# A change to a kernel

A Trainium2 kernel in Tile for eight cores. Each change is traced through the code before it is run; then its result is given, and at the end why.

## The inputs

From the reference program:

~~~python
kernel_name = 'mk_prb_d1_jaxref_r4_321df6'
_drawn_inputs = setup_float32
def setup_float32(seed: int=0):
    np.random.seed(seed)
    _w = jnp.asarray
    def _L0_attn_setup():
        import jax, jax.numpy as jnp
        import numpy as np
        NUM_HEADS = 16
        ROPE_BASE = 10000.0
        def _rotate_half(x):
            half = x.shape[-1] // 2
            x1, x2 = (x[..., :half], x[..., half:])
            return jnp.concatenate((-x2, x1), axis=-1)
        def _rope_cos_sin(seq_len, dim, dtype):
            inv_freq = 1.0 / ROPE_BASE ** (jnp.arange(0, dim, 2, dtype=jnp.float32) / dim)
            t = jnp.arange(seq_len, dtype=jnp.float32)
            freqs = jnp.einsum('i,j->ij', t, inv_freq)
            emb = jnp.concatenate((freqs, freqs), axis=-1)
            return (emb.astype(dtype), None)
        key = jax.random.key(0)
        k1, k2, k3 = jax.random.split(key, 3)
        B, S, D = (4, 256, 512)
        return {'hidden_states': jax.random.normal(k1, (B, S, D), dtype=jnp.float32), 'w_qkv': jax.random.normal(k2, (3 * D, D), dtype=jnp.float32) * 0.02, 'b_qkv': jax.random.normal(k3, (3 * D,), dtype=jnp.float32) * 0.02}
    _L0_attn_in = _L0_attn_setup()
    def _L0_ffn_setup():
        import jax, jax.numpy as jnp
        import numpy as np
        GROUP_SIZE = 64
        def ternary_quant(w_fp32, g=GROUP_SIZE):
            w = w_fp32.astype(jnp.bfloat16)
            w_g = w.reshape(-1, g)
            scale = jnp.clip(jnp.mean(jnp.abs(w_g), axis=-1, keepdims=True), 1e-08, None)
            q = jnp.clip(jnp.round(w_g / scale), -1, 1)
            w_hat = (q * scale).reshape(w.shape)
            return w + jax.lax.stop_gradient(w_hat - w)
        def rms_norm(x):
            eps = jnp.finfo(x.dtype).eps.astype(jnp.float32)
            xf = x.astype(jnp.float32)
            inv = jax.lax.rsqrt(jnp.mean(xf * xf, axis=-1, keepdims=True) + eps)
            return (xf * inv).astype(x.dtype)
        key = jax.random.key(0)
        k1, k2, k3 = jax.random.split(key, 3)
        B, S, D = (2, 512, 512)
        H = 4 * D
        x = jax.random.normal(k1, (B, S, D), dtype=jnp.float32).astype(jnp.bfloat16)
        w_gate_up = jax.random.normal(k2, (2 * H, D), dtype=jnp.float32) * 0.02
        w_proj = jax.random.normal(k3, (D, H), dtype=jnp.float32) * 0.02
        return {'x': x, 'w_gate_up': w_gate_up, 'w_proj': w_proj}
    _L0_ffn_in = _L0_ffn_setup()
    _d = {'L0_attn_hidden_states': _L0_attn_in['hidden_states'], 'L0_attn_w_qkv': _L0_attn_in['w_qkv'], 'L0_attn_b_qkv': _L0_attn_in['b_qkv'], 'L0_ffn_w_gate_up': _L0_ffn_in['w_gate_up'], 'L0_ffn_w_proj': _L0_ffn_in['w_proj']}
    _x0 = _d['L0_attn_hidden_states']
    _d['L0_attn_hidden_states'] = jax.random.normal(jax.random.fold_in(jax.random.key(0), 1), (1, 4096, 512), dtype=_x0.dtype)
    del _x0
    return _d
def setup_float32(seed=0):
    import zlib
    import numpy as np
    out = dict(_drawn_inputs(seed))
    spreads = {}
    factors = {'L0_attn_w_qkv': 2.983, 'L0_attn_b_qkv': 3.284}
    for name, (base, spread) in spreads.items():
        noise = np.random.default_rng([zlib.crc32(name.encode()), seed]).standard_normal(out[name].shape)
        drawn = base * np.exp(spread * noise) if base else spread * noise
        out[name] = jnp.asarray(drawn.astype(out[name].dtype))
    for name, factor in factors.items():
        out[name] = (out[name] * factor).astype(out[name].dtype)
    return out
def setup_inputs():
    return {k: jnp.asarray(v).astype(jnp.bfloat16) for k, v in setup_float32(0).items()}
~~~

## The kernel

This version passes the check below. Parts that the changes do not touch are left out, as marked.

~~~python
import math
import numpy as np
import concourse.bass as bass
from concourse import mybir
F32 = mybir.dt.float32
BF = mybir.dt.bfloat16
I32 = mybir.dt.int32
ALU = mybir.AluOpType
ACT = mybir.ActivationFunctionType
AX = mybir.AxisListType
ENG = mybir.EngineType
GROUPS = [list(range(8))]
EIGHT = ("core_a", "core_b", "hbm")
S, D, HD = 4096, 512, 32
SCALE = 1.0 / math.sqrt(HD)
TOP = 86.0
PAIR_LIMIT = (TOP / SCALE) ** 2 * 0.97
VS = 2.0 ** -20
L_LOW, L_HIGH, L_FLOOR = VS * math.exp(-50.0), VS * math.exp(TOP - 0.5), 1e-32
MAGIC = 12582912.0
LN_EPS = 1e-5
RMS_EPS = float(np.finfo(np.float32).eps)
def input_shard_spec():
    return {
        "L0_attn_w_qkv": (EIGHT, None),
        "L0_attn_b_qkv": (EIGHT,),
        "L0_ffn_w_gate_up": (EIGHT, None),
        "L0_ffn_w_proj": (None, EIGHT),
    }
def rope_tables():
    inv = 1.0 / 10000.0 ** (np.arange(0, HD, 2, dtype=np.float32) / HD)
    ang = np.arange(S, dtype=np.float32)[None, :] * inv.astype(np.float32)[:, None]
    cos, sin = np.cos(ang), np.sin(ang)
    c = np.concatenate([cos, cos], 0)
    s = np.concatenate([-sin, sin], 0)
    return np.tile(c, (4, 1)).astype(np.float32), np.tile(s, (4, 1)).astype(np.float32)
def kernel(tc, ins, outs):
# ... lines 38 to 44 left out
    cos_d = nc.inline_tensor(cosn.astype(ml_dtypes.bfloat16), name="rope_cos")
    sin_d = nc.inline_tensor(sinn.astype(ml_dtypes.bfloat16), name="rope_sin")
    id_d = nc.inline_tensor(np.eye(128).astype(ml_dtypes.bfloat16), name="ident")
    bones_d = nc.inline_tensor(np.kron(np.eye(4), np.ones((32, 1))).astype(ml_dtypes.bfloat16), name="bones")
    PSUM = bass.MemoryType.PSUM
    with (
        tc.tile_pool(name="const", bufs=1) as cp,
        tc.tile_pool(name="work", bufs=2) as wk,
        tc.tile_pool(name="pp", bufs=6) as ppool,
        tc.tile_pool(name="psS", bufs=3, space=PSUM) as psS,
        tc.tile_pool(name="psV", bufs=1, space=PSUM) as psV,
        tc.tile_pool(name="psF", bufs=1, space=PSUM) as psF,
        tc.tile_pool(name="scratch", bufs=1, space=bass.MemoryType.DRAM) as dp,
    ):
        xT = [cp.tile([128, 8, 4, 128], BF, name=f"xT{i}") for i in range(4)]
        orecv = [xT[s // 2][:, 4 * (s % 2):4 * (s % 2) + 4].rearrange("p r k t -> p (r k t)").rearrange("p (r f) -> p r f", r=8)
                 for s in range(8)]
        wgu = cp.tile([128, 4, 8, 4, 128], BF, name="wgu")
        wp = cp.tile([128, 8, 2, 512], BF, name="wp")
        frecv = [cp.tile([128, 8, 64], BF, name=f"frecv{i}") for i in range(4)]
        fsend = [cp.tile([128, 8, 64], BF, name=f"fsend{i}") for i in range(4)]
        QK = cp.tile([128, S], BF, name="QK")
        KQ = cp.tile([128, S], BF, name="KQ")
        V = cp.tile([128, 32, 2, 33], BF, name="V")
        hT = cp.tile([128, 16, 512], BF, name="hT")
        xn, gu_raw, gu_q, guT = (hT[:, 4 * a:4 * a + 4, :] for a in range(4))
        mine = cp.tile([128, 4, 4, 128], BF, name="mine")
        xt = cp.tile([128, 4, 512], BF, name="xt")
        attn = cp.tile([128, 8, 256], BF, name="attn")
        qk_d = dp.tile([128, S], BF, name="qk_d")
        wp_raw = cp.tile([128, 4, 256], BF, name="wp_raw")
        wp_q = cp.tile([128, 4, 256], BF, name="wp_q")
        wpT = cp.tile([128, 2, 512], BF, name="wpT")
        ident = cp.tile([128, 128], BF, name="ident")
        bones = cp.tile([128, 4], BF, name="bones")
        wq_raw = cp.tile([128, 512], BF, name="wq_raw")
        wv_raw = cp.tile([64, 512], BF, name="wv_raw")
        wA = cp.tile([128, 4, 128], BF, name="wA")
        wV = cp.tile([128, 4, 64], BF, name="wV")
        bqk = cp.tile([128, 1], BF, name="bqk")
        bcol = cp.tile([128, 1], F32, name="bcol")
        bv = cp.tile([128, 64], BF, name="bv")
        bvs = cp.tile([128, 64], F32, name="bvs")
        mhalf = cp.tile([128, 4], F32, name="mhalf")
        cmask = cp.tile([128, 2, 128], F32, name="cmask")
        onesrow = cp.tile([1, 128], BF, name="onesrow")
        ones32 = cp.tile([128, 128], F32, name="ones32")
        ssacc = cp.tile([128, 512], F32, name="ssacc")
        rr = cp.tile([128, 4], F32, name="rr")
        rstd = cp.tile([128, 4], F32, name="rstd")
        kp = cp.tile([1, 2], F32, name="kp")
        run = cp.tile([1, 1], F32, name="run")
        lall = cp.tile([128, 64], F32, name="lall")
        gfin = cp.tile([128, 1], F32, name="gfin")
        cnt = cp.tile([128, 1], I32, name="cnt")
        order = tc.manual_schedule()
        order.__enter__()
        pid = nc.sync.partition_id()
        nc.gpsimd.memset(mhalf[:], -0.5)
        x4 = x[0].rearrange("(i t) c -> t i c", i=4)
        nc.sync.dma_start(out=xt[:, 0, :], in_=x4[bass.ds(pid * 128, 128), 0, :])
        nc.sync.dma_start(out=xt[:, 1:4, :], in_=x4[bass.ds(pid * 128, 128), 1:4, :])
        nc.scalar.dma_start(out=ident[:], in_=id_d[:, :])
        wsrc = wqkv[:, :].rearrange("(h t d) c -> t h d c", h=2, t=3)
# ... lines 109 to 111 left out
        cs = [None] * 8
        def load_cs(j):
            cs[j] = wk.tile([128, 2, 512], BF, name="cs", bufs=4)
            nc.sync.dma_start(out=cs[j][:, 0, :], in_=cos_d[:, 512 * j:512 * j + 512])
            nc.sync.dma_start(out=cs[j][:, 1, :], in_=sin_d[:, 512 * j:512 * j + 512])
        with nc.allow_non_contiguous_dma(reason="bias columns"):
            bsrc = bqkv[:].rearrange("(h t d) -> t h d", h=2, t=3)
            for t in range(2):
                nc.gpsimd.dma_start(out=bqk[64 * t:64 * t + 64, :], in_=bsrc[t].unsqueeze(2))
            nc.gpsimd.dma_start(out=bv[:].rearrange("p (h d) -> p h d", h=2), in_=bsrc[2].partition_broadcast(128))
        nc.sync.dma_start(out=gu_raw[:], in_=wgu_in[:, :].rearrange("(m p) c -> p m c", p=128))
        load_cs(0)
        load_cs(1)
        nc.sync.dma_start(out=bones[:], in_=bones_d[:, :])
        nc.sync.dma_start(out=wp_raw[:], in_=wp_in[:, :].rearrange("(m p) c -> p m c", p=128))
        load_cs(2)
        load_cs(3)
        warm = cp.tile([1, 1], F32, name="warm")
        nc.vector.memset(warm[:], 0.0)
        nc.scalar.activation(warm[:], warm[:], ACT.Exp)
        nc.vector.memset(onesrow[:], 1.0)
        nc.vector.memset(ones32[:], 1.0)
        nc.vector.memset(kp[:], 0.0)
        nc.vector.memset(run[:], 0.0)
        nc.vector.memset(gfin[:], 1.0)
        coll = tc.collective(
            replica_groups=GROUPS, sems=21,
            shared_outs=[*(t[:] for t in xT), wgu[:], wp[:], *(t[:] for t in frecv)])
        with coll as cc:
            def gather(sem, dst, src, dst_tile):
                inc = cc.remote_dma_broadcast_einops(dst, src, remote_sem=cc.sems[sem], repeat="R p f -> S p R f")
                cc.wait_inc(cc.sems[sem], inc, acquire=[dst_tile])
            tq = psS.tile([128, 4, 128], BF, name="tq", tag="S")
            for kd in range(4):
                nc.tensor.transpose(tq[:, kd, :], wq_raw[:, 128 * kd:128 * kd + 128], ident[:])
            tv = psS.tile([128, 4, 64], BF, name="tv", tag="S")
            for kd in range(4):
# ... lines 149 to 152 left out
            def ln_stats(i):
                st = wk.tile([128, 6], F32, name="st")
                mv = wk.tile([128, 2], F32, name="mv", bufs=4)
                nc.vector.bn_stats(st[:], xt[:, i, :])
                nc.vector.bn_aggr(mv[:], st[:])
                nc.vector.tensor_scalar(mv[:, 1:2], mv[:, 1:2], LN_EPS, None, op0=ALU.add)
                nc.gpsimd.tensor_tensor(rstd[:, i:i + 1], mv[:, 1:2], mhalf[:, 0:1], op=ALU.pow)
                mvs.append(mv)
            def ln_apply(i):
                nc.vector.tensor_scalar(xn[:, i, :], xt[:, i, :], mvs[i][:, 0:1], rstd[:, i:i + 1],
                                        op0=ALU.subtract, op1=ALU.mult)
                tp = psS.tile([128, 4, 128], BF, name="tp", tag="S")
                for kd in range(4):
                    nc.tensor.transpose(tp[:, kd, :], xn[:, i, 128 * kd:128 * kd + 128], ident[:])
                nc.scalar.copy(mine[:, i, :, :], tp[:])
            def send_x(i):
                gather(i, xT[i][:].rearrange("p r k t -> p r (k t)"), mine[:, i, :, :].rearrange("p k t -> p (k t)"), xT[i][:])
            quant = {}
            def quant_a(key, raw, qt, n):
                g = n // 64
                src = raw.rearrange("p (g e) -> p g e", e=64)
                sc = cp.tile([128, g], F32, name=f"sc{key}")
                scb = cp.tile([128, g], BF, name=f"scb{key}")
                inv = cp.tile([128, g], F32, name=f"inv{key}")
                nc.vector.tensor_reduce(sc[:], src, axis=AX.X, op=ALU.add, apply_absolute_value=True)
                nc.vector.tensor_scalar(scb[:], sc[:], 1.0 / 64, 1e-8, op0=ALU.mult, op1=ALU.max)
                nc.vector.reciprocal(inv[:], scb[:])
                q = qt.rearrange("p (g e) -> p g e", e=64)
                nc.gpsimd.tensor_tensor(q, src, inv[:].unsqueeze(2).to_broadcast([128, g, 64]), op=ALU.mult)
                quant[key] = (qt, q, scb, g)
            def quant_b(key):
                qt, q, scb, g = quant[key]
                nc.vector.tensor_scalar(qt, qt, MAGIC, MAGIC, op0=ALU.add, op1=ALU.subtract)
                nc.vector.tensor_scalar(qt, qt, 1.0, -1.0, op0=ALU.min, op1=ALU.max)
                nc.gpsimd.tensor_tensor(q, q, scb[:].unsqueeze(2).to_broadcast([128, g, 64]), op=ALU.mult)
            def gu_send(m):
                tw = psF.tile([128, 4, 128], BF, name="tw", tag="F")
                for kd in range(4):
                    nc.tensor.transpose(tw[:, kd, :], gu_q[:, m, 128 * kd:128 * kd + 128], ident[:])
                dst = guT[:, m, :].rearrange("p (k t) -> p k t", k=4)
                nc.scalar.copy(dst, tw[:])
                gather(4 + m, wgu[:, m].rearrange("p r k t -> p r (k t)"), guT[:, m, :], wgu[:, m])
            def wp_send():
                for hb in range(2):
                    tw = psF.tile([128, 4, 128], BF, name="tw", tag="F")
                    for m in range(4):
                        nc.tensor.transpose(tw[:, m, :], wp_q[:, m, 128 * hb:128 * hb + 128], ident[:])
                    nc.vector.tensor_copy(wpT[:, hb, :], tw[:].rearrange("p m t -> p (m t)"))
                gather(8, wp[:].rearrange("p r k t -> p r (k t)"), wpT[:].rearrange("p k t -> p (k t)"), wp[:])
            raws, qbs, sqs, mxs = {}, {}, {}, {}
            def qk_mm(j, pool, tag):
                i, r0 = j // 2, 4 * (j % 2)
                ps = pool.tile([128, 512], F32, name="ps", tag=tag)
                for kd in range(4):
                    nc.tensor.matmul(ps[:], wA[:, kd, :], xT[i][:, r0:r0 + 4, kd, :], start=kd == 0, stop=kd == 3)
                qb = wk.tile([128, 512], BF, name="qb", bufs=3)
                sq = wk.tile([128, 512], BF, name="sq")
                if j < 2:
                    nc.scalar.activation(qb[:], ps[:], ACT.Identity, bias=bcol[:, 0:1])
                    nc.scalar.activation(sq[:], ps[:], ACT.Square, bias=bcol[:, 0:1])
                else:
                    nc.vector.tensor_scalar(qb[:], ps[:], bcol[:, 0:1], None, op0=ALU.add)
                    nc.gpsimd.tensor_tensor(sq[:], qb[:], qb[:], op=ALU.mult)
                qbs[j], sqs[j] = qb, sq
            def rope(j, between=()):
                between = list(between)
                def fill():
                    if between:
                        between.pop(0)()
                qb = qbs[j]
                sh = wk.tile([128, 512], BF, name="sh")
                t1 = wk.tile([128, 512], BF, name="t1")
                if j % 2 == 0:
                    raws[j // 2] = wk.tile([128, 1024], BF, name="raw")
                raw = raws[j // 2][:, 512 * (j % 2):512 * (j % 2) + 512]
                nc.gpsimd.tensor_tensor(t1[:], qb[:], cs[j][:, 0, :], op=ALU.mult)
                nc.vector.stream_shuffle(sh[:], qb[:], [(a + 16) % 32 for a in range(32)])
                fill()
                nc.vector.tensor_tensor(sh[:], sh[:], cs[j][:, 1, :], op=ALU.mult)
                fill()
                nc.vector.tensor_tensor(raw, t1[:], sh[:], op=ALU.add)
                while between:
                    fill()
                if j + 4 < 8:
                    load_cs(j + 4)
                nc.sync.dma_start(out=qk_d[:, 512 * j:512 * j + 512], in_=raw)
            def swap(sl, eng=None):
                if eng is nc.scalar:
                    nc.scalar.copy(KQ[0:64, sl], QK[64:128, sl])
                    nc.scalar.copy(KQ[64:128, sl], QK[0:64, sl])
                else:
                    nc.vector.tensor_copy(KQ[0:64, sl], QK[64:128, sl])
                    nc.vector.tensor_copy(KQ[64:128, sl], QK[0:64, sl])
            def v_chunk(i, pool, tag):
                ps = pool.tile([128, 8, 64], F32, name="ps", tag=tag)
                for r in range(8):
                    for kd in range(4):
                        nc.tensor.matmul(ps[:, r, :], xT[i][:, r, kd, :], wV[:, kd, :], start=kd == 0, stop=kd == 3)
                nc.vector.tensor_tensor(
                    V[:, 8 * i:8 * i + 8, :, 0:32], ps[:].rearrange("p r (h d) -> p r h d", h=2),
                    bvs[:].rearrange("p (h d) -> p h d", h=2).unsqueeze(1).to_broadcast([128, 8, 2, 32]), op=ALU.add)
            gates = {}
            def norm1(j):
                ps = psF.tile([4, 512], F32, name="ps", tag="F")
                nc.tensor.matmul(ps[:], bones[:], sqs[j][:], start=True, stop=True)
                if j % 2 == 0:
                    mxs[j // 2] = wk.tile([4, 2, 4], BF, name="mx")
                nc.vector.tensor_reduce(mxs[j // 2][:, j % 2, :], ps[:].rearrange("p (b t) -> p b t", b=4), axis=AX.X, op=ALU.max)
            def norm2_ops(i):
                ps = psF.tile([1, 4, 8], F32, name="ps", tag="F")
                q = wk.tile([1, 2, 8], F32, name="row")
                k1, k2, k3, k4 = (wk.tile([1, 2, 9], F32, name=f"kp{a}") for a in range(4))
                pr = wk.tile([1, 2, 8], F32, name="pr")
                rm = wk.tile([1, 1], F32, name="rm")
                gt = wk.tile([1, 1], BF, name="gt")
                gates[i] = gt
                def shift(dst, src, n):
                    def f():
                        nc.vector.tensor_copy(dst[:, :, 0:n], src[:, :, 0:n])
                        nc.vector.tensor_tensor(dst[:, :, n:9], src[:, :, n:9], src[:, :, 0:9 - n], op=ALU.max)
                    return f
                def start():
                    for g in range(4):
                        nc.tensor.matmul(ps[:, g, :], ident[0:4, g:g + 1], mxs[i][:].rearrange("p c b -> p (c b)"), start=True, stop=True)
                    nc.vector.tensor_copy(k1[:, :, 1:9], ps[:, 2:4, :])
                    nc.vector.tensor_copy(k1[:, :, 0], kp[:])
                    nc.vector.tensor_copy(q[:], ps[:, 0:2, :])
                def last():
                    nc.vector.tensor_copy(kp[:], k1[:, :, 8])
                    nc.vector.tensor_tensor(run[:], run[:], rm[:], op=ALU.max)
                    nc.vector.tensor_scalar(gt[:], run[:], PAIR_LIMIT, None, op0=ALU.is_le)
                def prod():
                    nc.vector.tensor_tensor(pr[:], q[:], k1[:, :, 0:8], op=ALU.mult)
                    nc.vector.tensor_reduce(rm[:], pr[:].rearrange("p h b -> p (h b)"), axis=AX.X, op=ALU.max)
                return [start, shift(k2, k1, 1), shift(k3, k2, 2), shift(k4, k3, 4), shift(k1, k4, 8), prod, last]
            def norm2(i):
                for f in norm2_ops(i):
                    f()
            gbs = {}
            def norm3(i):
                ps = psF.tile([128, 1], F32, name="ps", tag="F")
                nc.tensor.matmul(ps[:], onesrow[:], gates[i][:], start=True, stop=True)
                gb = wk.tile([128, 1], F32, name="gb")
                nc.vector.tensor_copy(gb[:], ps[:])
                gbs[i] = gb
            def gate_qk(i, c0, c1, eng=None):
                sl = slice(1024 * i + c0, 1024 * i + c1)
                nc.vector.tensor_scalar(QK[:, sl], raws[i][:, c0:c1], gbs[i][:], None, op0=ALU.mult)
                swap(sl, eng)
            gates_m1 = {}
            def ffn_gate(k):
                m, r = k // 4, k % 4
                ps = psF.tile([128, 512], F32, name="ps", tag="F")
                for kd in range(4):
                    nc.tensor.matmul(ps[:], wgu[:, m, r, kd, :], mine[:, :, kd, :], start=kd == 0, stop=kd == 3)
                gc = wk.tile([128, 512], F32, name="gc")
                nc.vector.tensor_copy(gc[:], ps[:])
                gates_m1[k] = gc
            def ffn_act(k):
                gc = gates_m1[k]
                th = wk.tile([128, 512], F32, name="th")
                nc.scalar.activation(th[:], gc[:], ACT.Tanh, scale=0.5)
                m1 = wk.tile([128, 512], F32, name="m1")
                nc.vector.scalar_tensor_tensor(m1[:], th[:], 1.0, gc[:], op0=ALU.add, op1=ALU.mult)
                gates_m1[k] = m1
            def ffn_up(k):
                m, r = k // 4, k % 4
                hi = 4 * r + m
                ps = psF.tile([128, 512], F32, name="ps", tag="F")
                for kd in range(4):
                    nc.tensor.matmul(ps[:], wgu[:, m, 4 + r, kd, :], mine[:, :, kd, :], start=kd == 0, stop=kd == 3)
                nc.vector.scalar_tensor_tensor(hT[:, hi, :], gates_m1[k][:], 0.5, ps[:], op0=ALU.mult, op1=ALU.mult)
                if k == 0:
                    nc.gpsimd.tensor_tensor(ssacc[:], hT[:, hi, :], hT[:, hi, :], op=ALU.mult)
                else:
                    hsq = wk.tile([128, 512], F32, name="hsq")
                    nc.gpsimd.tensor_tensor(hsq[:], hT[:, hi, :], hT[:, hi, :], op=ALU.mult)
                    nc.gpsimd.tensor_tensor(ssacc[:], ssacc[:], hsq[:], op=ALU.add)
            def ffn_ss():
                ps = psF.tile([128, 4], F32, name="ps", tag="F")
                for tt in range(4):
                    nc.tensor.matmul(ps[:, tt:tt + 1], ssacc[:, 128 * tt:128 * tt + 128], ones32[:, 0:1], start=True, stop=True)
                ssm = wk.tile([128, 4], F32, name="ssm")
                nc.vector.tensor_scalar(ssm[:], ps[:], 1.0 / 2048, RMS_EPS, op0=ALU.mult, op1=ALU.add)
                nc.gpsimd.tensor_tensor(rr[:], ssm[:], mhalf[:], op=ALU.pow)
            proj_ps = {}
            def ffn_proj(tt, part):
                if part == 0:
                    proj_ps[tt] = psF.tile([128, 512], F32, name="ps", tag="F")
                ps = proj_ps[tt]
                for m in range(4 * part, 4 * part + 4):
                    nc.tensor.matmul(ps[:], hT[:, m, 128 * tt:128 * tt + 128], wp[:, m // 2, m % 2, :], start=m == 0, stop=m == 15)
                if part == 3:
                    nc.vector.scalar_tensor_tensor(fsend[tt][:], ps[:].rearrange("p (s f) -> p s f", s=8), rr[:, tt:tt + 1],
                                                   xt[:, tt, :].rearrange("p (s f) -> p s f", s=8), op0=ALU.mult, op1=ALU.add)
                    inc = cc.remote_dma_broadcast_einops(frecv[tt][:], fsend[tt][:], remote_sem=cc.sems[9 + tt], rearrange="R p S f -> S p R f")
                    cc.wait_inc(cc.sems[9 + tt], inc, acquire=[frecv[tt][:]])
# ... lines 350 to 356 left out
            def segs(u):
                s, kind, kb = u
                if kind in ("full", "A"):
                    return [(kb, 0, 0)]
                if kind == "B":
                    return [(kb, 1, 0), (kb + 2, 3, 384)]
                return [(kb, 2, 0)]
            def scores(ns, after_first=None):
                tiles = {}
                for n in ns:
                    u = units[n]
                    s = u[0]
                    g = 64 * (n % 2)
                    kt, qt = (KQ, QK) if g == 0 else (QK, KQ)
                    ps = psS.tile([128, 2, 512], F32, name="sc", tag="S")
                    tiles[n] = ps
                    for h in range(2):
                        p0 = g + 32 * h
                        for kb, qb, col in segs(u):
                            w = 128 * (4 - qb)
                            nc.tensor.matmul(ps[:, h, col:col + w], kt[p0:p0 + 32, 128 * kb:128 * kb + 128],
                                             qt[p0:p0 + 32, 512 * s + 128 * qb:512 * s + 512],
                                             start=True, stop=True, tile_position=(p0, 0))
                for n in ns:
                    u = units[n]
                    ps = tiles[n]
                    if u[1] != "full":
                        for kb, qb, col in segs(u):
                            blk = ps[:, :, col:col + 128]
                            nc.vector.scalar_tensor_tensor(blk, blk, TOP / SCALE, cmask[:], op0=ALU.min, op1=ALU.add)
                    P = ppool.tile([128, 2, 512], BF, name="P")
                    w = 256 if u[1] == "C" else 512
                    nc.scalar.activation(P[:, :, 0:w], ps[:, :, 0:w], ACT.Exp, scale=SCALE)
                    probs[n] = P
                    if after_first is not None:
                        after_first()
                        after_first = None
            acc = {}
            def pv(n):
                u = units[n]
                s = u[0]
                P = probs.pop(n)
                first = s not in acc
                if first:
                    acc[s] = psV.tile([128, 4, 2, 33], F32, name="acc")
                a = acc[s]
                done = n == last[s]
                for kb, qb0, col in segs(u):
                    for h in range(2):
                        for qb in range(qb0, 4):
                            c = col + 128 * (qb - qb0)
                            nc.tensor.matmul(a[:, qb, h, :], P[:, h, c:c + 128], V[:, kb, h, :],
                                             start=first, stop=(done and h == 1 and qb == 3), skip_group_check=True)
                            first = False
                if s == 7 and u[1] == "C":
                    nc.vector.tensor_copy(lall[:, 56:64].rearrange("p (q h) -> p q h", q=4), a[:, :, :, 32])
                if done:
                    av = wk.tile([128, 4, 2, 33], F32, name="av")
                    nc.vector.tensor_copy(av[:], a[:])
                    l = av[:, :, :, 32]
                    if s < 7:
                        nc.vector.tensor_copy(lall[:, 8 * s:8 * s + 8].rearrange("p (q h) -> p q h", q=4), l)
                    rl = wk.tile([128, 4, 2, 1], F32, name="rl")
                    nc.vector.tensor_scalar(rl[:, :, :, 0], l, L_FLOOR, None, op0=ALU.max)
                    nc.vector.reciprocal(rl[:], rl[:])
                    if s == 7:
                        nc.vector.tensor_scalar(rl[:], rl[:], gfin[:], None, op0=ALU.mult)
                    nc.vector.tensor_tensor(attn[:, s, :].rearrange("p (q h d) -> p q h d", q=4, h=2), av[:, :, :, 0:32],
                                            rl[:].to_broadcast([128, 4, 2, 32]), op=ALU.mult)
            def flag():
                lm = wk.tile([128, 2], F32, name="lm")
# ... lines 428 to 431 left out
                nv = wk.tile([1, 1], F32, name="nv")
                nc.vector.tensor_scalar(nv[:], run[:], PAIR_LIMIT, None, op0=ALU.is_gt)
                ps = psF.tile([128, 1], F32, name="ps", tag="F")
# ... lines 435 to 439 left out
            def safe_path():
# ... lines 441 to 444 left out
                P = flat[:, 8192:12288]
                PT = flat[:, 12288:16384].rearrange("p (k t) -> p k t", k=32)
# ... lines 447 to 451 left out
                qidx = wk.tile([128, 4], F32, name="qidx", bufs=1)
# ... lines 453 to 455 left out
                with tc.For_i(0, 32, 1) as qb:
                    for h in range(2):
                        p0 = 32 * h
                        for c in range(4):
                            ps = psS.tile([128, 2, 512], F32, name="sc", tag="S")
# ... lines 461 to 466 left out
                        mxr = wk.tile([128, 1], F32, name="mxr")
# ... lines 468 to 470 left out
                        for c in range(4):
                            tp = psS.tile([128, 8, 128], BF, name="tp", tag="S")
# ... lines 473 to 475 left out
                        o = psF.tile([128, 33], F32, name="o", tag="F")
                        for k in range(32):
                            nc.tensor.matmul(o[:], PT[:, k, :], V[:, k, h, :], start=k == 0, stop=k == 31)
                        rl = wk.tile([128, 1], F32, name="rlf")
                        nc.vector.reciprocal(rl[:], o[:, 32:33])
                        nc.vector.tensor_scalar(av_[:, bass.ds(qb * 64 + p0, 32)], o[:, 0:32], rl[:], None, op0=ALU.mult)
                    nc.vector.tensor_scalar(qidx[:], qidx[:], 128.0, None, op0=ALU.add)
                nc.vector.tensor_tensor(frecv[3][:, 4:8, :], frecv[3][:, 4:8, :], attn[:, 7, :].rearrange("p (q f) -> p q f", q=4), op=ALU.add)
            def finish(s):
                i, r0 = s // 2, 4 * (s % 2)
                fin = wk.tile([128, 256], BF, name="fin", bufs=5)
                nc.vector.tensor_tensor(fin[:].rearrange("p (q f) -> p q f", q=4), attn[:, s, :].rearrange("p (q f) -> p q f", q=4),
                                        frecv[i][:, r0:r0 + 4, :], op=ALU.add)
                gather(12 + 1 + s, orecv[s], fin[:], orecv[s])
            def store(s):
                with nc.allow_non_contiguous_dma(reason="128-byte runs"):
                    for qb in range(4):
                        r = 512 * s + 128 * qb
                        nc.sync.dma_start(out=out[0, r:r + 128, :].rearrange("p (r f) -> p r f", r=8),
                                          in_=orecv[s][:, :, 64 * qb:64 * qb + 64])
            scratch = psS.tile([128, 512], F32, name="scratch", tag="S")
            ln_stats(0)
            ln_stats(1)
            ln_apply(0)
            ln_stats(2)
            ln_apply(1)
            ln_stats(3)
            ln_apply(2)
            send_x(0)
            ln_apply(3)
            send_x(1)
            nc.vector.tensor_copy(bcol[:], bqk[:])
            nc.vector.tensor_scalar(bvs[:], bv[:], VS, None, op0=ALU.mult)
            def qa_(m):
                quant_a(f"g{m}", gu_raw[:, m, :], gu_q[:, m, :], 512)
            qa_(0)
            send_x(2)
            qa_(1)
            send_x(3)
            quant_b("g0")
            qa_(2)
            quant_b("g1")
            qa_(3)
            gu_send(0)
            quant_b("g2")
            gu_send(1)
            quant_b("g3")
            gu_send(2)
            for _ in range(8):
                nc.tensor.matmul(scratch[:], ident[:], mine[:, 0, :, :], start=True, stop=True)
            nc.gpsimd.memset(V[:, :, :, 32:33], VS)
            nc.gpsimd.memset(cmask[:], 0.0)
            nc.gpsimd.affine_select(out=cmask[:], in_=cmask[:], pattern=[[0, 2], [1, 128]], compare_op=ALU.is_ge,
                                    fill=-1.0e5, base=0, channel_multiplier=-1)
            qk_mm(0, psS, "S")
            qk_mm(1, psS, "S")
            norm1(0)
            norm1(1)
            rope(0)
            rope(1, norm2_ops(0))
            norm3(0)
            gate_qk(0, 0, 512)
            v_chunk(0, psS, "S")
            scores([0, 1])
            gate_qk(0, 512, 1024)
            scores([2])
            gu_send(3)
            pv(0)
            pv(1)
            main = {}
            aux = {}
            seq = []
            def do_qk(j):
                def f():
                    qk_mm(j, psF, "F")
                    rope(j)
                return ("qk", j, f)
            for tok in (["q2", "q3", "v1"] + ["f"] * 3 + ["q4", "q5", "v2"] + ["f"] * 7 + ["q6", "q7", "v3"] + ["f"] * 6 + ["ss"]
                        + ["p0", "p1", "p2", "p3"]):
                if tok[0] == "q":
                    seq.append(do_qk(int(tok[1])))
                elif tok[0] == "v":
                    seq.append(("v", int(tok[1]), lambda i=int(tok[1]): v_chunk(i, psF, "F")))
                elif tok == "f":
                    k = sum(1 for e in seq if e[0] == "gate")
                    seq.append(("gate", k, lambda k=k: ffn_gate(k)))
                    seq.append(("up", k, lambda k=k: ffn_up(k)))
                elif tok == "ss":
                    seq.append(("ss", 0, ffn_ss))
                else:
                    for part in range(4):
                        seq.append(("p", 0, lambda tt=int(tok[1]), part=part: ffn_proj(tt, part)))
            first_b = 0
            for a, (kind, j, f) in enumerate(seq):
                b = first_b + a
                main[b] = (kind, j, f)
                if kind == "qk" and j % 2:
                    i = j // 2
                    late = 0 if j == 3 else 1
                    aux.setdefault(b + late, []).append(lambda j=j: norm1(j - 1))
                    aux.setdefault(b + 1 + late, []).append(lambda j=j: norm1(j))
                    aux.setdefault(b + 2 + late, []).append(lambda i=i: norm2(i))
                    aux.setdefault(b + (2 if j == 3 else 4), []).append(lambda i=i: norm3(i))
                    aux.setdefault(b + (2 if j == 3 else 4), []).append(lambda i=i: gate_qk(i, 0, 512))
                    aux.setdefault(b + (2 if j == 3 else 4), []).append(lambda i=i: gate_qk(i, 512, 1024))
            aux.setdefault(6, []).append(lambda: quant_a("p", wp_raw[:].rearrange("p m c -> p (m c)"), wp_q[:].rearrange("p m c -> p (m c)"), 1024))
            aux.setdefault(9, []).append(lambda: quant_b("p"))
            aux.setdefault(12, []).append(wp_send)
            end_main = first_b + len(seq)
            main[0][2]()
            pairs = [[2 * a + 1, 2 * a + 2] for a in range(1, (n_units + 1) // 2)]
            pairs = [[n for n in p if n < n_units] for p in pairs]
            queue = [2]
            checked = False
            sent = 0
            stored = 0
            pend_act = None
            flag_b = None
            for b, ns in enumerate(pairs, start=1):
                if pend_act is not None:
                    scores(ns, lambda k=pend_act: ffn_act(k))
                    pend_act = None
                else:
                    scores(ns)
                for f in aux.get(b, []):
                    f()
                for n in queue:
# ... lines 603 to 634 left out
~~~

## The check

Each version is built for the chip and then run in the instruction-level simulator with its race detector on. The run must end, and the outputs must be finite and agree with the reference within bounds. A version can fail by a data race, a semaphore race, a deadlock, NaN or inf, wrong values, a read of memory that it has not written, or a refusal by the build. The simulator fills memory that was never written with NaN and refuses most reads of bytes that still belong to an earlier tile. Tile gives a tile its slot at its first write; tiles of one tag take their slots in the order in which the code first writes them, while other ready work may be reordered; a deadlock over slots is found when the kernel is built. The race detector takes semaphore waits and drains, with what follows from them, as order. Queue order serves between TensorE's matmuls and transposes, except in the row-tile case below; on another engine it does not order a compute instruction's write after an earlier compute instruction's read, whatever the distance. It also counts as data races, when nothing orders them, two engines on one PSUM bank and 32-partition quadrant, reads included; two matmuls from different row tiles of one tiling mode into one bank and quadrant; and two Pool instructions in which different Q7 cores both read or both write the same 16 partitions, the cores being counted from each operand's start partition. A wait on an engine's compute instruction covers its earlier compute instructions. Most reads of SBUF or PSUM bytes last written under another tensor's name are refused, padding included.

## Change 1, to the kernel above

~~~diff
--- before.py
+++ after.py
@@ -83,8 +83,8 @@
         wV = cp.tile([128, 4, 64], BF, name="wV")
         bqk = cp.tile([128, 1], BF, name="bqk")
         bcol = cp.tile([128, 1], F32, name="bcol")
-        bv = cp.tile([128, 64], BF, name="bv")
-        bvs = cp.tile([128, 64], F32, name="bvs")
+        bv = cp.tile([1, 64], BF, name="bv")
+        bvrow = cp.tile([1, 512], BF, name="bvrow")
         mhalf = cp.tile([128, 4], F32, name="mhalf")
         cmask = cp.tile([128, 2, 128], F32, name="cmask")
         onesrow = cp.tile([1, 128], BF, name="onesrow")
@@ -109,23 +109,21 @@
         for t in range(2):
             nc.scalar.dma_start(out=wq_raw[64 * t:64 * t + 64, :], in_=wsrc[t])
         nc.scalar.dma_start(out=wv_raw[:], in_=wsrc[2])
-        cs = [None] * 8
-        def load_cs(j):
-            cs[j] = wk.tile([128, 2, 512], BF, name="cs", bufs=4)
-            nc.sync.dma_start(out=cs[j][:, 0, :], in_=cos_d[:, 512 * j:512 * j + 512])
-            nc.sync.dma_start(out=cs[j][:, 1, :], in_=sin_d[:, 512 * j:512 * j + 512])
+        cs = [None] * 4
+        def load_cs(i):
+            cs[i] = wk.tile([128, 2, 1024], BF, name="cs")
+            nc.sync.dma_start(out=cs[i][:, 0, :], in_=cos_d[:, 1024 * i:1024 * i + 1024])
+            nc.sync.dma_start(out=cs[i][:, 1, :], in_=sin_d[:, 1024 * i:1024 * i + 1024])
         with nc.allow_non_contiguous_dma(reason="bias columns"):
             bsrc = bqkv[:].rearrange("(h t d) -> t h d", h=2, t=3)
             for t in range(2):
                 nc.gpsimd.dma_start(out=bqk[64 * t:64 * t + 64, :], in_=bsrc[t].unsqueeze(2))
-            nc.gpsimd.dma_start(out=bv[:].rearrange("p (h d) -> p h d", h=2), in_=bsrc[2].partition_broadcast(128))
+            nc.gpsimd.dma_start(out=bv[:].rearrange("p (h d) -> p h d", h=2), in_=bsrc[2].unsqueeze(0))
         nc.sync.dma_start(out=gu_raw[:], in_=wgu_in[:, :].rearrange("(m p) c -> p m c", p=128))
         load_cs(0)
         load_cs(1)
         nc.sync.dma_start(out=bones[:], in_=bones_d[:, :])
         nc.sync.dma_start(out=wp_raw[:], in_=wp_in[:, :].rearrange("(m p) c -> p m c", p=128))
-        load_cs(2)
-        load_cs(3)
         warm = cp.tile([1, 1], F32, name="warm")
         nc.vector.memset(warm[:], 0.0)
         nc.scalar.activation(warm[:], warm[:], ACT.Exp)
@@ -199,62 +197,60 @@
                         nc.tensor.transpose(tw[:, m, :], wp_q[:, m, 128 * hb:128 * hb + 128], ident[:])
                     nc.vector.tensor_copy(wpT[:, hb, :], tw[:].rearrange("p m t -> p (m t)"))
                 gather(8, wp[:].rearrange("p r k t -> p r (k t)"), wpT[:].rearrange("p k t -> p (k t)"), wp[:])
-            raws, qbs, sqs, mxs = {}, {}, {}, {}
-            def qk_mm(j, pool, tag):
+            raws, qbs, sqs, mxs, shs, t1s, qks = {}, {}, {}, {}, {}, {}, {}
+            def qk_mm(j, pool, tag, on_act=False):
                 i, r0 = j // 2, 4 * (j % 2)
+                if j % 2 == 0:
+                    qbs[i] = wk.tile([128, 1024], BF, name="qb")
+                    sqs[i] = wk.tile([128, 1024], BF, name="sq", bufs=1)
+                    shs[i] = wk.tile([128, 1024], BF, name="sh", bufs=1)
+                    t1s[i] = wk.tile([128, 1024], BF, name="t1", bufs=1)
+                    raws[i] = wk.tile([128, 1024], BF, name="raw")
+                c = slice(512 * (j % 2), 512 * (j % 2) + 512)
                 ps = pool.tile([128, 512], F32, name="ps", tag=tag)
                 for kd in range(4):
                     nc.tensor.matmul(ps[:], wA[:, kd, :], xT[i][:, r0:r0 + 4, kd, :], start=kd == 0, stop=kd == 3)
-                qb = wk.tile([128, 512], BF, name="qb", bufs=3)
-                sq = wk.tile([128, 512], BF, name="sq")
-                if j < 2:
-                    nc.scalar.activation(qb[:], ps[:], ACT.Identity, bias=bcol[:, 0:1])
-                    nc.scalar.activation(sq[:], ps[:], ACT.Square, bias=bcol[:, 0:1])
+                if on_act:
+                    nc.scalar.activation(qbs[i][:, c], ps[:], ACT.Identity, bias=bcol[:, 0:1])
+                    nc.scalar.activation(sqs[i][:, c], ps[:], ACT.Square, bias=bcol[:, 0:1])
                 else:
-                    nc.vector.tensor_scalar(qb[:], ps[:], bcol[:, 0:1], None, op0=ALU.add)
-                    nc.gpsimd.tensor_tensor(sq[:], qb[:], qb[:], op=ALU.mult)
-                qbs[j], sqs[j] = qb, sq
-            def rope(j, between=()):
-                between = list(between)
-                def fill():
-                    if between:
-                        between.pop(0)()
-                qb = qbs[j]
-                sh = wk.tile([128, 512], BF, name="sh")
-                t1 = wk.tile([128, 512], BF, name="t1")
-                if j % 2 == 0:
-                    raws[j // 2] = wk.tile([128, 1024], BF, name="raw")
-                raw = raws[j // 2][:, 512 * (j % 2):512 * (j % 2) + 512]
-                nc.gpsimd.tensor_tensor(t1[:], qb[:], cs[j][:, 0, :], op=ALU.mult)
-                nc.vector.stream_shuffle(sh[:], qb[:], [(a + 16) % 32 for a in range(32)])
-                fill()
-                nc.vector.tensor_tensor(sh[:], sh[:], cs[j][:, 1, :], op=ALU.mult)
-                fill()
-                nc.vector.tensor_tensor(raw, t1[:], sh[:], op=ALU.add)
-                while between:
-                    fill()
-                if j + 4 < 8:
-                    load_cs(j + 4)
-                nc.sync.dma_start(out=qk_d[:, 512 * j:512 * j + 512], in_=raw)
-            def swap(sl, eng=None):
+                    nc.vector.tensor_scalar(qbs[i][:, c], ps[:], bcol[:, 0:1], None, op0=ALU.add)
+            def square(i, c0, c1):
+                nc.gpsimd.tensor_tensor(sqs[i][:, c0:c1], qbs[i][:, c0:c1], qbs[i][:, c0:c1], op=ALU.mult)
+            def rope_cos(i, c0, c1, eng):
+                eng.tensor_tensor(t1s[i][:, c0:c1], qbs[i][:, c0:c1], cs[i][:, 0, c0:c1], op=ALU.mult)
+            def rope_sh(i, c0, c1):
+                nc.vector.stream_shuffle(shs[i][:, c0:c1], qbs[i][:, c0:c1], [(a + 16) % 32 for a in range(32)])
+            def rope_sin(i, c0, c1):
+                nc.vector.tensor_tensor(shs[i][:, c0:c1], shs[i][:, c0:c1], cs[i][:, 1, c0:c1], op=ALU.mult)
+            def rope_add(i, c0, c1):
+                nc.vector.tensor_tensor(raws[i][:, c0:c1], t1s[i][:, c0:c1], shs[i][:, c0:c1], op=ALU.add)
+                if c1 == 1024:
+                    if i + 2 < 4:
+                        load_cs(i + 2)
+                    nc.sync.dma_start(out=qk_d[:, 1024 * i:1024 * i + 1024], in_=raws[i][:])
+            def swap(sl, eng):
                 if eng is nc.scalar:
                     nc.scalar.copy(KQ[0:64, sl], QK[64:128, sl])
                     nc.scalar.copy(KQ[64:128, sl], QK[0:64, sl])
                 else:
-                    nc.vector.tensor_copy(KQ[0:64, sl], QK[64:128, sl])
-                    nc.vector.tensor_copy(KQ[64:128, sl], QK[0:64, sl])
-            def v_chunk(i, pool, tag):
+                    eng.tensor_copy(KQ[0:64, sl], QK[64:128, sl])
+                    eng.tensor_copy(KQ[64:128, sl], QK[0:64, sl])
+            def v_chunk(i, pool, tag, on_act=False):
                 ps = pool.tile([128, 8, 64], F32, name="ps", tag=tag)
+                nc.tensor.matmul(ps[:].rearrange("p r f -> p (r f)"), onesrow[:], bvrow[:], start=True, stop=False, skip_group_check=True)
                 for r in range(8):
                     for kd in range(4):
-                        nc.tensor.matmul(ps[:, r, :], xT[i][:, r, kd, :], wV[:, kd, :], start=kd == 0, stop=kd == 3)
-                nc.vector.tensor_tensor(
-                    V[:, 8 * i:8 * i + 8, :, 0:32], ps[:].rearrange("p r (h d) -> p r h d", h=2),
-                    bvs[:].rearrange("p (h d) -> p h d", h=2).unsqueeze(1).to_broadcast([128, 8, 2, 32]), op=ALU.add)
+                        nc.tensor.matmul(ps[:, r, :], xT[i][:, r, kd, :], wV[:, kd, :], start=False, stop=kd == 3, skip_group_check=True)
+                dst, src = V[:, 8 * i:8 * i + 8, :, 0:32], ps[:].rearrange("p r (h d) -> p r h d", h=2)
+                if on_act:
+                    nc.scalar.copy(dst, src)
+                else:
+                    nc.vector.tensor_copy(dst, src)
             gates = {}
             def norm1(j):
                 ps = psF.tile([4, 512], F32, name="ps", tag="F")
-                nc.tensor.matmul(ps[:], bones[:], sqs[j][:], start=True, stop=True)
+                nc.tensor.matmul(ps[:], bones[:], sqs[j // 2][:, 512 * (j % 2):512 * (j % 2) + 512], start=True, stop=True)
                 if j % 2 == 0:
                     mxs[j // 2] = wk.tile([4, 2, 4], BF, name="mx")
                 nc.vector.tensor_reduce(mxs[j // 2][:, j % 2, :], ps[:].rearrange("p (b t) -> p b t", b=4), axis=AX.X, op=ALU.max)
@@ -295,7 +291,7 @@
                 gb = wk.tile([128, 1], F32, name="gb")
                 nc.vector.tensor_copy(gb[:], ps[:])
                 gbs[i] = gb
-            def gate_qk(i, c0, c1, eng=None):
+            def gate_qk(i, c0, c1, eng):
                 sl = slice(1024 * i + c0, 1024 * i + c1)
                 nc.vector.tensor_scalar(QK[:, sl], raws[i][:, c0:c1], gbs[i][:], None, op0=ALU.mult)
                 swap(sl, eng)
@@ -312,7 +308,7 @@
                 gc = gates_m1[k]
                 th = wk.tile([128, 512], F32, name="th")
                 nc.scalar.activation(th[:], gc[:], ACT.Tanh, scale=0.5)
-                m1 = wk.tile([128, 512], F32, name="m1")
+                m1 = th
                 nc.vector.scalar_tensor_tensor(m1[:], th[:], 1.0, gc[:], op0=ALU.add, op1=ALU.mult)
                 gates_m1[k] = m1
             def ffn_up(k):
@@ -494,66 +490,110 @@
                         nc.sync.dma_start(out=out[0, r:r + 128, :].rearrange("p (r f) -> p r f", r=8),
                                           in_=orecv[s][:, :, 64 * qb:64 * qb + 64])
             scratch = psS.tile([128, 512], F32, name="scratch", tag="S")
+            def qa_(m):
+                quant_a(f"g{m}", gu_raw[:, m, :], gu_q[:, m, :], 512)
             ln_stats(0)
+            ln_apply(0)
             ln_stats(1)
-            ln_apply(0)
+            send_x(0)
             ln_stats(2)
             ln_apply(1)
+            send_x(1)
             ln_stats(3)
             ln_apply(2)
-            send_x(0)
+            nc.vector.tensor_copy(bcol[:], bqk[:])
+            nc.vector.tensor_scalar(bvrow[:].rearrange("p (r f) -> p r f", r=8), bv[:].unsqueeze(1).to_broadcast([1, 8, 64]), VS, None, op0=ALU.mult)
             ln_apply(3)
-            send_x(1)
-            nc.vector.tensor_copy(bcol[:], bqk[:])
-            nc.vector.tensor_scalar(bvs[:], bv[:], VS, None, op0=ALU.mult)
-            def qa_(m):
-                quant_a(f"g{m}", gu_raw[:, m, :], gu_q[:, m, :], 512)
-            qa_(0)
             send_x(2)
-            qa_(1)
-            send_x(3)
-            quant_b("g0")
-            qa_(2)
-            quant_b("g1")
-            qa_(3)
-            gu_send(0)
-            quant_b("g2")
-            gu_send(1)
-            quant_b("g3")
-            gu_send(2)
             for _ in range(8):
                 nc.tensor.matmul(scratch[:], ident[:], mine[:, 0, :, :], start=True, stop=True)
+            send_x(3)
             nc.gpsimd.memset(V[:, :, :, 32:33], VS)
             nc.gpsimd.memset(cmask[:], 0.0)
             nc.gpsimd.affine_select(out=cmask[:], in_=cmask[:], pattern=[[0, 2], [1, 128]], compare_op=ALU.is_ge,
                                     fill=-1.0e5, base=0, channel_multiplier=-1)
-            qk_mm(0, psS, "S")
-            qk_mm(1, psS, "S")
+            qa_(0)
+            qk_mm(0, psS, "S", True)
+            qk_mm(1, psS, "S", True)
+            rope_cos(0, 0, 512, nc.gpsimd)
             norm1(0)
             norm1(1)
-            rope(0)
-            rope(1, norm2_ops(0))
+            v_chunk(0, psS, "S", True)
+            rope_sh(0, 0, 512)
+            rope_sh(0, 512, 1024)
+            quant_b("g0")
+            rope_sin(0, 0, 512)
+            rope_cos(0, 512, 1024, nc.gpsimd)
+            rope_sin(0, 512, 1024)
+            rope_add(0, 0, 512)
+            ops = norm2_ops(0)
+            for f in ops[:2]:
+                f()
+            rope_add(0, 512, 1024)
+            for f in ops[2:]:
+                f()
+            gu_send(0)
             norm3(0)
-            gate_qk(0, 0, 512)
-            v_chunk(0, psS, "S")
+            gate_qk(0, 0, 512, nc.vector)
             scores([0, 1])
-            gate_qk(0, 512, 1024)
+            gate_qk(0, 512, 1024, nc.vector)
+            qk_mm(2, psF, "F")
             scores([2])
-            gu_send(3)
+            square(1, 0, 512)
+            qk_mm(3, psF, "F")
+            rope_sh(1, 0, 512)
+            rope_cos(1, 0, 512, nc.vector)
+            square(1, 512, 1024)
+            rope_sh(1, 512, 1024)
+            rope_cos(1, 512, 1024, nc.vector)
+            qa_(1)
+            norm1(2)
             pv(0)
             pv(1)
+            def step1():
+                v_chunk(1, psF, "F")
+                quant_b("g1")
+                rope_sin(1, 0, 1024)
+                qa_(2)
+            def step2():
+                rope_add(1, 0, 1024)
+                norm1(3)
+                quant_b("g2")
+                norm2(1)
+            def step3():
+                norm3(1)
+                gate_qk(1, 0, 512, nc.vector)
+                gate_qk(1, 512, 1024, nc.gpsimd)
+                gu_send(1)
+                qa_(3)
+            def step4():
+                quant_b("g3")
+                gu_send(2)
             main = {}
             aux = {}
             seq = []
-            def do_qk(j):
-                def f():
-                    qk_mm(j, psF, "F")
-                    rope(j)
-                return ("qk", j, f)
-            for tok in (["q2", "q3", "v1"] + ["f"] * 3 + ["q4", "q5", "v2"] + ["f"] * 7 + ["q6", "q7", "v3"] + ["f"] * 6 + ["ss"]
+            def qk_pair(i, part):
+                if part == 0:
+                    qk_mm(2 * i, psF, "F")
+                    square(i, 0, 512)
+                else:
+                    qk_mm(2 * i + 1, psF, "F")
+                    square(i, 512, 1024)
+                    rope_sh(i, 0, 1024)
+                    rope_cos(i, 0, 1024, nc.vector)
+            def gate_pair(i):
+                norm3(i)
+                gate_qk(i, 0, 1024, nc.gpsimd)
+            aux[1] = [step1]
+            aux[2] = [step2]
+            aux[3] = [step3]
+            aux[4] = [step4]
+            aux[5] = [lambda: gu_send(3)]
+            for tok in (["f"] * 5 + ["q4", "q5", "v2"] + ["f"] * 7 + ["q6", "q7", "v3"] + ["f"] * 4 + ["ss"]
                         + ["p0", "p1", "p2", "p3"]):
                 if tok[0] == "q":
-                    seq.append(do_qk(int(tok[1])))
+                    j = int(tok[1])
+                    seq.append(("qk", j, lambda j=j: qk_pair(j // 2, j % 2)))
                 elif tok[0] == "v":
                     seq.append(("v", int(tok[1]), lambda i=int(tok[1]): v_chunk(i, psF, "F")))
                 elif tok == "f":
@@ -565,24 +605,22 @@
                 else:
                     for part in range(4):
                         seq.append(("p", 0, lambda tt=int(tok[1]), part=part: ffn_proj(tt, part)))
-            first_b = 0
+            first_b = 3
             for a, (kind, j, f) in enumerate(seq):
                 b = first_b + a
                 main[b] = (kind, j, f)
                 if kind == "qk" and j % 2:
                     i = j // 2
-                    late = 0 if j == 3 else 1
-                    aux.setdefault(b + late, []).append(lambda j=j: norm1(j - 1))
-                    aux.setdefault(b + 1 + late, []).append(lambda j=j: norm1(j))
-                    aux.setdefault(b + 2 + late, []).append(lambda i=i: norm2(i))
-                    aux.setdefault(b + (2 if j == 3 else 4), []).append(lambda i=i: norm3(i))
-                    aux.setdefault(b + (2 if j == 3 else 4), []).append(lambda i=i: gate_qk(i, 0, 512))
-                    aux.setdefault(b + (2 if j == 3 else 4), []).append(lambda i=i: gate_qk(i, 512, 1024))
-            aux.setdefault(6, []).append(lambda: quant_a("p", wp_raw[:].rearrange("p m c -> p (m c)"), wp_q[:].rearrange("p m c -> p (m c)"), 1024))
-            aux.setdefault(9, []).append(lambda: quant_b("p"))
-            aux.setdefault(12, []).append(wp_send)
+                    aux.setdefault(b + 1, []).append(lambda i=i: rope_sin(i, 0, 1024))
+                    aux.setdefault(b + 1, []).append(lambda j=j: norm1(j - 1))
+                    aux.setdefault(b + 2, []).append(lambda i=i: rope_add(i, 0, 1024))
+                    aux.setdefault(b + 2, []).append(lambda j=j: norm1(j))
+                    aux.setdefault(b + 3, []).append(lambda i=i: norm2(i))
+                    aux.setdefault(b + 4, []).append(lambda i=i: gate_pair(i))
+            aux.setdefault(7, []).append(lambda: quant_a("p", wp_raw[:].rearrange("p m c -> p (m c)"), wp_q[:].rearrange("p m c -> p (m c)"), 1024))
+            aux.setdefault(10, []).append(lambda: quant_b("p"))
+            aux.setdefault(13, []).append(wp_send)
             end_main = first_b + len(seq)
-            main[0][2]()
             pairs = [[2 * a + 1, 2 * a + 2] for a in range(1, (n_units + 1) // 2)]
             pairs = [[n for n in p if n < n_units] for p in pairs]
             queue = [2]
~~~

### Trace

1. The hunks, in order.
 - Constants: `bv` becomes [1,64], `bvs` goes, `bvrow` [1,512] BF arrives.
 - `cs`: four tiles of [128,2,1024], two slots; `bv` is loaded into one partition.
 - `qk_mm` allocates 1024-column `qb` (2 slots), `sq`, `sh`, `t1` (1 slot each), `raw` (2).
 - `rope` is split into `rope_cos`, `rope_sh`, `rope_sin`, `rope_add`; `square` is separate.
 - `swap` takes any engine; `v_chunk` adds the bias by a K=1 matmul.
 - `norm1` slices `sqs`; `gate_qk` requires an engine; `m1 = th`.
 - The prologue is reordered; `step1` to `step4` and `gate_pair` are added; `first_b = 3`; the aux indices move.

2. Space. Per partition: `cs` 4×2 KiB to 2×4 KiB, level; `qb` 3 to 4 KiB; `sq`, `sh` and `t1` level; `bvs` 256 B becomes 1 KiB of `bvrow`; tag `m1` gives back 2×2 KiB. The net is a reduction. PSUM tags keep their sizes: S 3×2 banks, acc 1, F 1.

3. Is the bias matmul right? `onesrow` [1,128] is the stationary operand and `bvrow` [1,512] the moving one, so every row receives `bvrow`. It is written as (r f) with f = (h d), the layout of `ps`. Scaling a bf16 by 2^-20 is exact. The Trainium skill's PSUM page says a first_mm matmul clears the bank's written bits over the quadrants it writes and sets those of its columns. Here it covers all 512 columns and four quadrants. The 32 later matmuls with `start=False` therefore add to it. The bytes are written by the DMA to `bv`, then by VectorE to `bvrow`, before `v_chunk(0)`. The arithmetic holds.

4. Do single slots lock up? `cs[2]` reuses `cs[0]`'s slot. `load_cs(2)` runs in `rope_add(0, 512, 1024)`, after both cos and both sin products of pair 0. `sqs[1]` is first written by `square(1, 0, 512)`, after `norm1(0)` and `norm1(1)`. `shs[1]` and `t1s[1]` are first written after both `rope_add(0, ...)` calls. `raws[2]` is written after both `gate_qk(0, ...)` calls. F tiles follow one another with readers issued in the same order: `gu_send(0)`, `norm3(0)`, `qk_mm(2)`, `qk_mm(3)`, `norm1(2)`. No cycle appears.

5. `m1 = th`: `scalar_tensor_tensor` reads and writes the same addresses element for element, after the ScalarE Tanh through a tracked dependency. Closed.

6. Does hT's overlay survive? `ffn_up(1)` writes `hT[:, 4]`, which is `gu_raw[:, 0]`, at b=6; its reader `qa_(0)` is in the prologue. `ffn_up(2)` writes `hT[:, 8]`, which is `gu_q[:, 0]`, after `gu_send(0)`. Gate k=4 (m=1) comes at b=11, after `gu_send(1)` at b=3; `gu_send(2)` and `gu_send(3)` are at b=4 and 5. The f tokens number 5+7+4=16, as before. Closed.

7. What does the swap on Pool do? `step3`, at b=3, calls `gate_qk(1, 512, 1024, nc.gpsimd)`, issuing
 `eng.tensor_copy(KQ[0:64, sl], QK[64:128, sl])` and `eng.tensor_copy(KQ[64:128, sl], QK[0:64, sl])`.
 Counting cores from each operand's start: in the first copy core 0 reads partitions 64 to 79 and writes 0 to 15. In the second it reads 0 to 15 and writes 64 to 79. Every full-height Pool instruction uses core 4 for 64 to 79.
 The Trainium skill's GPSIMD page says consecutive Pool instructions are no barrier between Q7 cores and asks for a wait on the producer's completion semaphore between them.

8. Is there such a wait before the copies? The Pool instruction ahead of them is `nc.gpsimd.tensor_tensor(q, q, scb[:]...)` of `quant_b("g2")` in `step2`; its core 4 reads and writes 64 to 79. The copies wait for VectorE's write of `QK`. VectorE's work after that multiply is `norm2(1)`, the copy of `gb` and the gating, none of which reads `gu_q[:, 2]`. Its consumer is `gu_send(2)` in `step4`, later. PE's `norm3(1)` matmul also precedes that transpose. No printed chain from the multiply reaches the copies.

9. And after them? `qa_(3)` closes `step3` with `nc.gpsimd.tensor_tensor(q, src, inv...)`. It waits for VectorE's reciprocal, and VectorE has read nothing of `KQ`. Its core 4 writes 64 to 79 while core 0 of the second copy writes 64 to 79. This pair has no data dependency, hence no tracked edge. It is the pair of Pool accesses that the check counts as a data race. `gate_pair` repeats the shape for pairs 2 and 3.

10. Is pair 2 of QK ready in time? `seq` has 10 entries for five f tokens, then q4 at index 10 and q5 at 11, so q5 has b=14. `aux.setdefault(b + 4, ...)` puts `gate_pair(2)` at b=18. Query block s has 4s full units plus A, B and C: 3, 7, 11, 15, so blocks 0 to 3 fill units 0 to 35. The unit list is left out, but `segs` gives these counts, and one acc slot keeps each block together.
 Pair b is [2b+1, 2b+2], so unit 36 falls at b=17, and `scores(ns)` precedes the aux calls. Unit 36 belongs to s≥4 and reads QK or KQ columns from 2048 up, which `gate_pair(2)` writes only at b=18. In the old code q5 had b=10 and the gating was at 14, in time for 17. Here units 36 to 38 read columns never written: a second fault, later in the run.
 For pair 3, q7 is at index 28, b=31, gated at 35; s=6 starts at unit 78, b=38. That one is in time.

11. Weighing. Two faults stand: unordered Pool instructions with shifted core maps at b=3, and scores at b=17 on columns of QK and KQ not yet written. Both follow from the issue order. The Pool race is met first, fourteen trips earlier; a read of unwritten memory is the next likeliest result, should the builder order the Pool instructions by itself. A data race is forecast.

Verdict before the run: it fails with a data race (chance of passing: 4 in 100).

### Result

The version read memory that it had not written, or went out of bounds.

~~~text
concourse.bass_interp.WorkerFailure: Worker process crashed during simulation: 1 (exit code 1), 5 (exit code 1), 7 (exit code 1)
Worker 1 raised RuntimeError: Attempt to read data for sbuf tensor KQ_129 (id: 21) accessed memory that's uninitialized
(The other workers' errors are in this exception's `raised`, and on stderr.)
~~~

## Trying a fix

Step 10 found this fault: q5 at b=14 puts `gate_pair(2)` at b=18, while unit 36 is scored at b=17 on `KQ` and `QK` columns from 2048. Worker 1's line names `KQ_129`, likely through a diagonal unit's stationary operand. Pair 3 is in time. Steps 7 to 9's Pool swaps are mended too.

~~~diff
--- before.py
+++ after.py
@@ -564,5 +564,5 @@
                 norm3(1)
                 gate_qk(1, 0, 512, nc.vector)
-                gate_qk(1, 512, 1024, nc.gpsimd)
+                gate_qk(1, 512, 1024, nc.vector)
                 gu_send(1)
                 qa_(3)
@@ -584,5 +584,5 @@
             def gate_pair(i):
                 norm3(i)
-                gate_qk(i, 0, 1024, nc.gpsimd)
+                gate_qk(i, 0, 1024, nc.vector)
             aux[1] = [step1]
             aux[2] = [step2]
@@ -590,5 +590,5 @@
             aux[4] = [step4]
             aux[5] = [lambda: gu_send(3)]
-            for tok in (["f"] * 5 + ["q4", "q5", "v2"] + ["f"] * 7 + ["q6", "q7", "v3"] + ["f"] * 4 + ["ss"]
+            for tok in (["f"] * 3 + ["q4", "q5", "v2"] + ["f"] * 9 + ["q6", "q7", "v3"] + ["f"] * 4 + ["ss"]
                         + ["p0", "p1", "p2", "p3"]):
                 if tok[0] == "q":
~~~

With three f tokens ahead, q4 is at b=9 and q5 at b=10, so `gate_pair(2)` falls at b=14, before b=17. The f tokens still number 16 and q6, q7 keep their places. Swaps on VectorE leave no Pool instruction with shifted cores. Space is unchanged. `norm2(2)` and `wp_send` now share b=13, one after the other on tag F. The left-out loop and faults that the crash hid are the remaining risk. Chance of passing: 70 in 100.

The patched version passed the check.

The run confirms that gating pair 2 at b=14 removes the early read; the patched version was not run on a chip. It is a cure. "likely through a diagonal unit's stationary operand" guesses at the left-out unit order. The two hunks that move swaps to VectorE were not tested alone, so no Pool race is proven; they give up the change's swaps on Pool for the second half of pair 1 and for pairs 2 and 3. The message names no trip, and the unit list and part of the loop are left out, so b=17 is worked out and not shown by the run.

## Why change 1 failed

The deciding rule is in the code: the only printed writer of those columns is issued after the read, so Tile has no earlier write for the matmul to wait on. Before the change two q tokens and v1 led `seq`, from b=0, and pair 2 was gated at b=14, three trips before its first use. A chip would compute scores from stale SBUF bytes, so it is harmed too (not run).

The trace in hindsight. Step 10 had the right cause and numbers. Step 11 went wrong by ranking the Pool race first: the early read follows from the printed trip numbers and the unit counts, whereas the race needed the absence of any wait. Step 10 says that `segs` gives these counts, which is too much: `segs` shows the kinds of unit and the key blocks of each, and the 4s full units are inferred from causal attention over 128-key blocks, since the unit list is left out.

Step 9 says "no data dependency, hence no tracked edge". That assumes that Tile adds no wait between such Pool instructions, and no printed line shows which waits it emits. The failing run reported a read of unwritten memory, and the patched version has no swap on Pool, so neither run bears out the second fault that step 11 says stands. The hazard is real on trn2 wherever no such wait is present.

A certain fault ranks above a possible one; by that rule a read of unwritten memory would have been forecast.

To carry over. When entries are added ahead of a producer in a hand-numbered schedule, recompute the trip at which its last write is issued and compare it with the trip of the first read, including which of the two comes first inside a trip.
